# A change to a kernel

A Trainium2 kernel in raw Bass. Each change is traced through the code before it is run; then its result is given, and at the end why.

## The inputs

From the reference program:

~~~python
kernel_name = 'mk_seq_preln_d1_jaxref_r8_da3bb0'
~~~

The reference program's inputs, by name, type and shape:

~~~text
L0_attn_x: float32 [8, 512, 128]
L0_attn_Wq: float32 [128, 128]
L0_attn_bq: float32 [128]
L0_attn_Wk: float32 [128, 128]
L0_attn_bk: float32 [128]
L0_attn_Wv: float32 [128, 128]
L0_attn_bv: float32 [128]
L0_attn_Wo: float32 [128, 128]
L0_attn_bo: float32 [128]
L0_ffn_Wg_s: float32 [256, 128]
L0_ffn_Wu_s: float32 [256, 128]
L0_ffn_Wd_s: float32 [128, 256]
L0_ffn_Wg: float32 [8, 256, 128]
L0_ffn_Wu: float32 [8, 256, 128]
L0_ffn_Wd: float32 [8, 128, 256]
L0_ffn_Wr: float32 [8, 128]
L0_ffn_rb: float32 [8]
~~~

## The kernel

This version passes the check below. Parts that the changes do not touch are left out, as marked.

~~~python
from contextlib import ExitStack
import numpy as np
import concourse.bass as bass
from concourse import mybir
ALU = mybir.AluOpType
ACT = mybir.ActivationFunctionType
F32 = mybir.dt.float32
F16 = mybir.dt.float16
U32 = mybir.dt.uint32
P = 128
ROWS, SEQ, DM = 8, 512, 128
HEADS, DK = 16, 8
GROUPS, PER = 4, 4
TT = SEQ // P
EXP, HID, CH = 9, 256, 2
ROUTED = EXP - 1
PAD = ROUTED + 6
EPS = 1e-5
GRID = 256.0
MAGIC = 1.5 * 2.0 ** 31
KSCALE = 16.0
QSCALE = (GRID / KSCALE) * 30.0 / (np.sqrt(DK) * 2.0 * np.pi)
SIN_SCALE = -float(np.nextafter(np.float32(2.0 * np.pi / GRID), np.float32(0.0)))
XSCALE, WSCALE = 256.0, 64.0
UNSCALE = 1.0 / (XSCALE * WSCALE)
# ... lines 26 to 42 stand in the diff
SROUNDS = [u - VROUNDS[u] for u in range(HALVES + 1)]
def sine_attention_moe_kernel(nc, x, wq, bq, wk, bk, wv, bv, wo, bo, wgu, wd, wr, rb, ident, out):
    with ExitStack() as ctx:
        def sb(name, shape, dt=F32):
            return ctx.enter_context(nc.sbuf_tensor(name, shape, dt))
# ... lines 48 to 51 left out
        score = [ps(f"score{i}", [P, 2, SEQ]) for i in range(2)]
        o_ps = ps("o_ps", [P, SEQ])
        g_ps = ps("g_ps", [P, SEQ])
        u_ps = ps("u_ps", [P, SEQ])
        d_ps = ps("d_ps", [P, SEQ])
# ... lines 57 to 63 left out
        wgu_hi = sb("wgu_hi", [P, EXP * 2 * HID], F16)
        wgu_lo = sb("wgu_lo", [P, EXP * 2 * HID], F16)
        wd_s = sb("wd_s", [P, EXP, CH, DM])
        wq_s, wk_s, wv_s, wo_s, id_s = (sb(n, [P, DM]) for n in ("wq_s", "wk_s", "wv_s", "wo_s", "id_s"))
        bv_s, bo_s = sb("bv_s", [P, DM]), sb("bo_s", [P, DM])
        bq_s, bk_s, bqs, bks = (sb(n, [P, 1]) for n in ("bq_s", "bk_s", "bqs", "bks"))
        wr_s, rb_s = sb("wr_s", [P, ROUTED]), sb("rb_s", [P, ROUTED])
        stats = [sb(f"stats{i}", [P, TT, 6]) for i in range(2)]
        mv = [sb(f"mv{i}", [P, TT, 2]) for i in range(2)]
        var_eps = [sb(f"var_eps{i}", [P, TT]) for i in range(2)]
        rstd = [sb(f"rstd{i}", [P, TT]) for i in range(2)]
        xn = [sb(f"xn{i}", [P, TT, DM]) for i in range(2)]
        turn_v, turn_p = sb("turn_v", [P, 1]), sb("turn_p", [P, 1])
        minus_half = sb("minus_half", [P, TT])
        xn_t = sb("xn_t", [P, SEQ])
        qf, kf = sb("qf", [P, SEQ]), sb("kf", [P, SEQ])
# ... lines 80 to 86 stand in the diff
        acc = sb("acc", [P, TT, DM])
        logit, tanh_z = sb("logit", [P, TT, ROUTED]), sb("tanh_z", [P, TT, ROUTED])
        prob, rest = sb("prob", [P, TT, PAD]), sb("rest", [P, TT, PAD])
        top8, wanted = sb("top8", [P, TT, 8]), sb("wanted", [P, TT, 8])
        weight = sb("weight", [P, TT, ROUTED])
        q_dram = nc.dram_tensor("q_parts", (2 * P, SEQ), F16, kind="Internal").ap()
        k_dram = nc.dram_tensor("k_parts", (2 * P, SEQ), F16, kind="Internal").ap()
        ld_x0, ld_x, ld_id, ld_wqk, ld_wv, ld_small, ld_wo, ld_gu, ld_r = (
            sem(n) for n in ("ld_x0", "ld_x", "ld_id", "ld_wqk", "ld_wv", "ld_small", "ld_wo", "ld_gu", "ld_r"))
# ... lines 96 to 98 left out
        weights_split = sem("weights_split")
# ... lines 100 to 106 left out
        xt1_done, xt_ready = sem("xt1_done"), sem("xt_ready")
        q_done, k_done, v_done = sem("q_done"), sem("k_done"), sem("v_done")
        qf_ready, kf_ready, v_ready = sem("qf_ready"), sem("kf_ready"), sem("v_ready")
        q_hi_ready, k_hi_ready = sem("q_hi_ready"), sem("k_hi_ready")
        q_split, k_split = sem("q_split"), sem("k_split")
        q_stored, k_stored = sem("q_stored"), sem("k_stored")
# ... lines 113 to 118 left out
        o_ready, y_done, x1_done = sem("o_ready"), sem("y_done"), sem("x1_done")
        xt2_done, x2_ready, x2_hi_ready, x2_lo_ready = (sem(n) for n in ("xt2_done", "x2_ready", "x2_hi_ready", "x2_lo_ready"))
        r_done, logit_ready, tanh_ready = sem("r_done"), sem("logit_ready"), sem("tanh_ready")
        prob_ready, top_ready, wanted_ready, rest_ready, weight_ready = (
            sem(n) for n in ("prob_ready", "top_ready", "wanted_ready", "rest_ready", "weight_ready"))
        gate_done, up_done, gate_ready, hid_ready, down_done = (
            sem(n) for n in ("gate_done", "up_done", "gate_ready", "hid_ready", "down_done"))
        scaled_ready = sem("scaled_ready")
        acc_added = sem("acc_added")
        acc_free = sem("acc_free")
        def x_row(b):
            return x_all[:, bass.ds(b * (TT * DM), TT * DM)]
        def x_tile(b, t):
            return x_all[:, bass.ds(b * (TT * DM) + t * DM, DM)]
# ... lines 133 to 145 stand in the diff
            x_tiles = x.rearrange("b (t p) d -> p b t d", p=P)
            out_rows = out.rearrange("b (t p) d -> b p t d", p=P)
            sync.dma_start(x_row(0).rearrange("p (t d) -> p t d", t=TT), x_tiles[:, 0]).then_inc(ld_x0, 16)
            sync.dma_start(wq_s[:, :], wq).then_inc(ld_wqk, 16)
            sync.dma_start(wk_s[:, :], wk).then_inc(ld_wqk, 16)
            sync.dma_start(wv_s[:, :], wv).then_inc(ld_wv, 16)
            for b in range(1, ROWS):
                sync.dma_start(x_all[:, b * TT * DM:(b + 1) * TT * DM].rearrange("p (t d) -> p t d", t=TT),
                               x_tiles[:, b]).then_inc(ld_x, 16)
            sync.dma_start(wgu_f[:, :].rearrange("p (e c) -> p e c", e=EXP),
                           wgu.rearrange("e p c -> p e c")).then_inc(ld_gu, 16)
            sync.dma_start(wo_s[:, :], wo).then_inc(ld_wo, 16)
            sync.dma_start(wd_s[:, :, :, :], wd.rearrange("e (c p) n -> p e c n", p=P)).then_inc(acc_free, 16)
            def spread(split_count, stored_count, par, name, split, stored_, loaded, dram):
                sync.wait_ge(split, split_count)
# ... lines 161 to 165 left out
                for g in range(4):
                    if name == "q":
                        sync.dma_start(queries[par][32 * g:32 * g + 32, :, :], whole[g // 2]).then_inc(loaded, 16)
                    else:
                        for a in range(PER):
                            r = 32 * g + DK * a
                            sync.dma_start(keys[par][r:r + DK, a::PER, :], rows[g % 2, a]).then_inc(loaded, 16)
            def prepare(n, par, first):
                split_count, stored_count = held(sync, n + 1), held(sync, n * 32 + 32)
                spread(split_count, stored_count, par, "q", q_split, q_stored, q_loaded, q_dram)
                if first:
                    sync.wait_ge(zero_k, 1)
                spread(split_count, stored_count, par, "k", k_split, k_stored, k_loaded, k_dram)
            def store(j):
                row, count = held(sync, j), held(sync, j * ROUTED + ROUTED)
                sync.wait_ge(acc_added, count)
# ... lines 182 to 194 stand in the diff
                sync.wait_ge(q_stored, 32 * ROWS)
                sync.wait_ge(k_stored, 32 * ROWS)
            steps(sync, prologue, step, epilogue)
        @block.tensor
        def _(pe):
            def transposes(n, which, bank):
                pe.wait_ge(xn_ready[which], n + 1)
# ... lines 202 to 219 stand in the diff
                j, kt, pair = u // 2 // TT, u // 2 % TT, u % 2
                if u == 0:
                    pe.wait_ge(q_loaded, b * 64 + 64)
                    pe.wait_ge(k_loaded, b * 256 + 256)
                if not (first and u < 2):
                    pe.wait_ge(reduced, b * HALVES + u - 1)
                for i in range(2):
                    mm = pe.matmul(score[u % 2][:, i, :], keys[par][:, j * PER + 2 * pair + i, kt * P:(kt + 1) * P],
                                   queries[par][:, j, :], start=True, stop=True)
                mm.then_inc(scored, 1)
            def sum_values(b, par, k, first):
                j, kt = k // TT, k % TT
                pe.wait_ge(sined, b * HALVES + 2 * k + 2)
                if k == 0:
                    pe.wait_ge(v_ready, b + 1)
                    if not first:
                        pe.wait_ge(o_ready, b)
                for a in range(PER):
                    h = (j * PER + a) * 32
# ... lines 239 to 277 stand in the diff
                                   start=(c == 0 and t == 0), stop=(c == CH - 1 and t == TT - 1),
                                   skip_group_check=True)
# ... lines 280 to 332 stand in the diff
            act.dma_start(id_s[:, :], ident).then_inc(ld_id, 16)
            act.dma_start(bq_s[:, :], bq).then_inc(ld_small, 16)
            act.dma_start(bk_s[:, :], bk).then_inc(ld_small, 16)
            act.dma_start(bv_s[:, :], bv.partition_broadcast(P)).then_inc(ld_small, 16)
            act.dma_start(bo_s[:, :], bo.partition_broadcast(P)).then_inc(ld_small, 16)
            act.dma_start(rb_s[:, :], rb.partition_broadcast(P)).then_inc(ld_small, 16)
            act.dma_start(wr_s[:, :], wr).then_inc(ld_r, 16)
            def copy_xt(n, first):
# ... lines 341 to 357 stand in the diff
            def sine(b, u, first):
                k = u // 2
                act.wait_ge(reduced, b * HALVES + u + 1)
                if not (first and k < 2):
                    act.wait_ge(summed, b * UNITS + k - 1)
                act.activation(attn[k % 2][:, 2 * (u % 2):2 * (u % 2) + 2, :], phase[u % 4][:, :, :], ACT.Sin,
                               scale=SIN_SCALE).then_inc(sined, 1)
# ... lines 365 to 374 stand in the diff
            def silu(j, p):
                act.wait_ge(gate_done, j * PIECES + p + 1)
                if p >= 2:
                    act.wait_ge(hid_ready, j * PIECES + p - 1)
                act.activation(gate[p % 2][:, :], g_ps[:, :], ACT.Silu, scale=UNSCALE).then_inc(gate_ready, 1)
            def prologue():
                act.preload_act_table(ACT.Silu)
                act.wait_ge(ld_small, 80)
                act.activation(bqs[:, :], bq_s[:, :], ACT.Copy, scale=float(QSCALE)).then_inc(bias_ready, 1)
                act.activation(bks[:, :], bk_s[:, :], ACT.Copy, scale=KSCALE).then_inc(bias_ready, 1)
                act.wait_ge(bias_ready, 2)
# ... lines 386 to 423 stand in the diff
            def turn_after(signal, count):
                dve.wait_ge(signal, count)
                dve.memset(turn_v[:, :], 0.0)
            def norm_stats(n, which):
                for t in range(TT):
                    ins = dve.bn_stats(stats[which][:, t, :], x_tile(n, t))
                ins.then_inc(stats_done[which], 1)
                turn_after(stats_done[which], n + 1)
                for t in range(TT):
                    ins = dve.bn_aggr(mv[which][:, t, :], stats[which][:, t, :])
                ins.then_inc(mv_done[which], 1)
                dve.wait_ge(mv_done[which], n + 1)
                dve.tensor_scalar(var_eps[which][:, :], mv[which][:, :, 1], EPS, None, ALU.add).then_inc(var_ready[which], 1)
            def norm_apply(n, which, first):
                dve.wait_ge(rstd_ready[which], n + 1)
                if which == 0 and not first:
                    dve.wait_ge(xt1_done, n)
                for t in range(TT):
                    ins = dve.tensor_scalar(xn[which][:, t, :], x_tile(n, t), mv[which][:, t, 0:1],
                                            rstd[which][:, t:t + 1], ALU.subtract, ALU.mult)
                ins.then_inc(xn_ready[which], 1)
# ... lines 445 to 451 stand in the diff
                    ins = dve.tensor_tensor(dst, src, bias, ALU.add)
                ins.then_inc(v_ready, 1)
            def round_turns(b, u, first):
                dve.wait_ge(scored, b * HALVES + u + 1)
                if not (first and u < 4):
                    dve.wait_ge(sined, b * HALVES + u - 3)
                dve.tensor_scalar(phase[u % 4][:, :, :], score[u % 2][:, :, :], MAGIC, None, ALU.add).then_inc(rounded_v, 1)
            def reduce_turns(b, u):
                if round_on_vector(u):
                    dve.wait_ge(rounded_v, b * VROUNDS[HALVES] + VROUNDS[u] + 1)
                else:
                    dve.wait_ge(rounded_s, b * SROUNDS[HALVES] + SROUNDS[u] + 1)
                dve.scalar_tensor_tensor(out=phase[u % 4][:, :, :], in0=phase[u % 4][:, :, :], scalar=MAGIC,
                                         in1=score[u % 2][:, :, :], op0=ALU.subtract, op1=ALU.subtract).then_inc(reduced, 1)
            def residual(j):
                dve.wait_ge(y_done, j + 1)
# ... lines 468 to 480 stand in the diff
                dve.tensor_scalar(prob[:, :, 0:ROUTED], tanh_z[:, :, :], 0.5, 0.5, ALU.mult, ALU.add).then_inc(prob_ready, 1)
                turn_after(prob_ready, j + 1)
                for t in range(TT):
                    ins = dve.max(top8[:, t, :], prob[:, t, 0:ROUTED])
# ... lines 485 to 488 left out
                for t in range(TT):
# ... lines 490 to 492 left out
                dve.tensor_tensor(weight[:, :, :], prob[:, :, 0:ROUTED], rest[:, :, 0:ROUTED], ALU.subtract).then_inc(weight_ready, 1)
            def hidden(j, p):
                dve.wait_ge(up_done, j * PIECES + p + 1)
                dve.wait_ge(gate_ready, j * PIECES + p + 1)
                if p >= 2:
                    dve.wait_ge(down_done, j * PIECES + p - 1)
                dve.scalar_tensor_tensor(out=hid[p % 2][:, :], in0=u_ps[:, :], scalar=UNSCALE, in1=gate[p % 2][:, :],
                                         op0=ALU.mult, op1=ALU.mult).then_inc(hid_ready, 1)
            def weigh(j, e):
                dve.wait_ge(down_done, j * PIECES + CH * (e + 1))
                d = d_ps[:, :].rearrange("p (t n) -> p t n", t=TT)
                if e == 0:
                    dve.wait_ge(acc_free, j * 16 + 16)
                    dve.tensor_tensor(acc[:, :, :].rearrange("p t n -> p (t n)"), d_ps[:, :], x_row(j), ALU.add).then_inc(scaled_ready, 1)
                    return
                if e > 2:
                    dve.wait_ge(acc_added, j * ROUTED + e - 2)
                if e == 1:
# ... lines 511 to 522 stand in the diff
                norm_stats(0, 0)
                norm_apply(0, 0, True)
# ... lines 525 to 567 stand in the diff
            def inv_sqrt(n, which):
                pool.wait_ge(var_ready[which], n + 1)
                pool.tensor_tensor(rstd[which][:, :], var_eps[which][:, :], minus_half[:, :], ALU.pow).then_inc(rstd_ready[which], 1)
            def add_bo(n):
                pool.wait_ge(xn_ready[0], n + 1)
                row = x_row(n).rearrange("p (t d) -> p t d", t=TT)
                pool.tensor_tensor(row, row, bo_s[:, :].unsqueeze(1).broadcast_to([P, TT, DM]), ALU.add).then_inc(res_ready, 1)
            def split(n, name, full, ready, hi_ready, done, stored_, first):
                pool.wait_ge(ready, n + 1)
                if not first:
                    pool.wait_ge(stored_, n * 32)
                pool.tensor_tensor(turn_p[:, :], minus_half[:, 0:1], minus_half[:, 0:1], ALU.add)
# ... lines 580 to 596 stand in the diff
                pool.memset(prob[:, :, :], -1.0)
                pool.memset(vals[0][:, :, :], 0.0)
                pool.memset(vals[1][:, :, :], 0.0)
# ... lines 600 to 602 left out
                prepare(0, True)
                pool.wait_ge(ld_gu, 16)
                pool.tensor_scalar(wgu_f[:, :], wgu_f[:, :], WSCALE, 1.0, ALU.mult, ALU.mult).then_inc(split_step, 1)
                pool.wait_ge(split_step, 1)
# ... lines 607 to 626 stand in the diff
    import concourse.bacc as _bacc
    from concourse.bass_utils import run_bass_kernel_spmd as _run
    order = np.arange(DM).reshape(PER, GROUPS, DK).transpose(1, 0, 2).reshape(-1)
    gate = np.concatenate([np.asarray(L0_ffn_Wg_s)[None], np.asarray(L0_ffn_Wg)]).transpose(0, 2, 1)
    up = np.concatenate([np.asarray(L0_ffn_Wu_s)[None], np.asarray(L0_ffn_Wu)]).transpose(0, 2, 1)
    down = np.concatenate([np.asarray(L0_ffn_Wd_s)[None], np.asarray(L0_ffn_Wd)]).transpose(0, 2, 1)
# ... lines 633 to 648 left out
~~~

## The check

Each version is built for the chip and then run in the instruction-level simulator with its race detector on. The run must end, and the outputs must be finite and agree with the reference within bounds. A version can fail by a data race, a semaphore race, a deadlock, NaN or inf, wrong values, a read of memory that it has not written, or a refusal by the build. The simulator fills memory that was never written with NaN and refuses most reads of bytes that still belong to an earlier tile. The race detector takes semaphore waits and drains, with what follows from them, as order. Queue order serves between TensorE's matmuls and transposes, except in the row-tile case below; on another engine it does not order a compute instruction's write after an earlier compute instruction's read, whatever the distance. It also counts as data races, when nothing orders them, two engines on one PSUM bank and 32-partition quadrant, reads included; two matmuls from different row tiles of one tiling mode into one bank and quadrant; and two Pool instructions in which different Q7 cores both read or both write the same 16 partitions, the cores being counted from each operand's start partition. A wait on an engine's compute instruction covers its earlier compute instructions. Most reads of SBUF or PSUM bytes last written under another tensor's name are refused, padding included.

## Change 1, to the kernel above

~~~diff
--- before.py
+++ after.py
@@ -26,17 +26,25 @@
 HALVES = 2 * GROUPS * TT
 UNITS = HALVES // 2
 PIECES = EXP * CH
-S_COPYO, S_OUT, S_RES = 2, 3, 4
+LAG = 4
+S_COPYO, S_OUT, S_RES = 3, 3, 4
 S_APPLY2, S_XT2, S_COPYX2 = 6, 7, 8
-S_ROUTE, S_LOGIT, S_TANH, S_TOP = 9, 10, 11, 12
+S_ROUTE, S_LOGIT, S_TANH, S_TOP = 9, 10, 11, 13
 S_LN1, S_APPLY1 = 0, 2
-S_XT1, S_COPYX1, S_Q, S_COPYQ, S_K, S_COPYK, S_V, S_COPYV = 3, 4, 5, 6, 7, 8, 9, 10
-S_FFN = 11
+S_XT1, S_COPYX1, S_Q, S_COPYQ, S_K, S_COPYK, S_V, S_COPYV = 3, 4, 6, 7, 8, 9, 10, 11
+S_FFN, FIRST_PIECES = 13, 13
+LATE = {0: 13, 1: 14, 2: 15, 5: 16, 12: 17}
+LATE_SLOT = {p: s for s, p in LATE.items()}
 def piece_slot(p):
-    return S_FFN + (p * (HALVES - 2 - S_FFN)) // (PIECES - 1)
-PIECES_AT = [[p for p in range(PIECES) if piece_slot(p) == s] for s in range(HALVES)]
-DOWN_AT = [[p for p in range(PIECES) if (piece_slot(p + 1) if p + 1 < PIECES else HALVES - 1) == s]
-           for s in range(HALVES)]
+    if p < FIRST_PIECES:
+        return S_FFN + (p * (HALVES - 1 - S_FFN)) // (FIRST_PIECES - 1)
+    return HALVES + LATE_SLOT[p]
+def down_slot(p):
+    return piece_slot(p + 1) if p + 1 < PIECES else piece_slot(p) + 1
+def pieces_at(which, s):
+    return [(back, p) for back in (2, 1) for p in range(PIECES) if which(p) == s + HALVES * (back - 1)]
+PIECES_AT = [pieces_at(piece_slot, s) for s in range(HALVES)]
+DOWN_AT = [pieces_at(down_slot, s) for s in range(HALVES)]
 def round_on_vector(u):
     return u % 4 == 3
 VROUNDS = [sum(round_on_vector(x) for x in range(u)) for u in range(HALVES + 1)]
@@ -80,7 +88,8 @@
         parts = {n: sb(n, [P, SEQ], F16) for n in ("q_hi", "q_lo", "k_hi", "k_lo")}
         o_t = sb("o_t", [P, SEQ])
         x2_t = sb("x2_t", [P, SEQ])
-        x2_hi, x2_lo = sb("x2_hi", [P, SEQ], F16), sb("x2_lo", [P, SEQ], F16)
+        x2_hi = [sb(f"x2_hi{i}", [P, SEQ], F16) for i in range(2)]
+        x2_lo = [sb(f"x2_lo{i}", [P, SEQ], F16) for i in range(2)]
         gate = [sb(f"gate{i}", [P, SEQ]) for i in range(2)]
         hid = [sb(f"hid{i}", [P, SEQ]) for i in range(2)]
         scaled = [sb(f"scaled{i}", [P, TT, DM]) for i in range(2)]
@@ -133,13 +142,25 @@
         block = ctx.enter_context(nc.Block())
         def held(eng, value):
             return value if isinstance(value, int) else eng.snap(value)
+        class Has:
+            def __init__(self, b):
+                loop = not isinstance(b, int)
+                self.first = not loop and b == 0
+                self.attend = loop or b < ROWS
+                self.next = loop or b + 1 < ROWS
+                self.prev = loop or 1 <= b
+                self.prev2 = loop or 2 <= b
+            def back(self, n):
+                return self.prev if n == 1 else self.prev2
         def steps(eng, prologue, step, epilogue):
             prologue()
-            step(0, 0, True, False)
-            with eng.Fori(0, (ROWS - 2) // 2) as i:
-                step(i * 2 + 1, 1, False, False)
-                step(i * 2 + 2, 0, False, False)
-            step(ROWS - 1, 1, False, True)
+            step(0, 0, Has(0))
+            step(1, 1, Has(1))
+            with eng.Fori(0, (ROWS - 4) // 2) as i:
+                step(i * 2 + 2, 0, Has(i))
+                step(i * 2 + 3, 1, Has(i))
+            for b in range(ROWS - 2, ROWS + 1):
+                step(b, b % 2, Has(b))
             epilogue()
         @block.sync
         def _(sync):
@@ -182,13 +203,13 @@
                 sync.dma_start(out_rows[bass.ds(row, 1)].rearrange("a p t d -> p (a t) d"), acc[:, :, :]).then_inc(acc_free, 16)
             def prologue():
                 prepare(0, 0, True)
-            def step(b, par, first, last):
-                if not last:
-                    if first:
+            def step(b, par, has):
+                if has.next:
+                    if has.first:
                         sync.wait_ge(consts, 1)
-                    prepare(b + 1, 1 - par, first)
-                if not first:
-                    store(b - 1)
+                    prepare(b + 1, 1 - par, has.first)
+                if has.prev2:
+                    store(b - 2)
             def epilogue():
                 store(ROWS - 1)
                 sync.wait_ge(acc_free, 16 * ROWS + 16)
@@ -202,18 +223,26 @@
                 for t in range(TT):
                     mm = pe.transpose(bank[:, t * P:(t + 1) * P], xn[which][:, t, :], id_s[:, :])
                 return mm
-            def xt1(n):
-                transposes(n, 0, d_ps).then_inc(xt1_done, 1)
-            def project_q(n):
+            def xt1(n, prev2):
+                if prev2:
+                    pe.wait_ge(hid_ready, (n - 3) * PIECES + LATE[2] + 1)
+                transposes(n, 0, u_ps).then_inc(xt1_done, 1)
+            def project_q(n, has):
                 pe.wait_ge(xt_ready, n + 1)
-                pe.matmul(d_ps[:, :], wq_s[:, :], xn_t[:, :], start=True, stop=True).then_inc(q_done, 1)
+                if has and has.prev2:
+                    pe.wait_ge(gate_ready, (n - 3) * PIECES + LATE[5] + 1)
+                elif has and has.prev:
+                    pe.wait_ge(x1_done, n - 1)
+                elif has:
+                    pe.wait_ge(v_ready, n)
+                pe.matmul(g_ps[:, :], wq_s[:, :], xn_t[:, :], start=True, stop=True).then_inc(q_done, 1)
             def project_k(n):
                 pe.wait_ge(qf_ready, n + 1)
-                pe.matmul(d_ps[:, :], wk_s[:, :], xn_t[:, :], start=True, stop=True).then_inc(k_done, 1)
+                pe.matmul(g_ps[:, :], wk_s[:, :], xn_t[:, :], start=True, stop=True).then_inc(k_done, 1)
             def project_v(n):
                 pe.wait_ge(kf_ready, n + 1)
                 for t in range(TT):
-                    mm = pe.matmul(d_ps[:, t * P:(t + 1) * P], xn_t[:, t * P:(t + 1) * P], wv_s[:, :],
+                    mm = pe.matmul(g_ps[:, t * P:(t + 1) * P], xn_t[:, t * P:(t + 1) * P], wv_s[:, :],
                                    start=True, stop=True)
                 mm.then_inc(v_done, 1)
             def scores(b, par, u, first):
@@ -239,39 +268,51 @@
                     mm = pe.matmul(o_ps[32 * a:32 * a + 32, :], vals[par][:, kt, h:h + 32], attn[k % 2][:, a, :],
                                    start=(k == 0), stop=(k == UNITS - 1))
                 mm.then_inc(summed, 1)
-            def project_out(j):
+            def project_out(j, prev2):
                 pe.wait_ge(o_ready, j + 1)
+                if prev2:
+                    pe.wait_ge(gate_ready, (j - 1) * PIECES + LATE[2] + 1)
+                else:
+                    pe.wait_ge(v_ready, j + 2)
                 for t in range(TT):
                     mm = pe.matmul(g_ps[:, t * P:(t + 1) * P], o_t[:, t * P:(t + 1) * P], wo_s[:, :],
                                    start=True, stop=True)
                 mm.then_inc(y_done, 1)
-            def xt2(j):
+            def xt2(j, prev2):
+                if prev2:
+                    pe.wait_ge(hid_ready, (j - 1) * PIECES + LATE[5] + 1)
                 transposes(j, 1, u_ps).then_inc(xt2_done, 1)
             def route(j):
                 pe.wait_ge(x2_ready, j + 1)
-                pe.wait_ge(x1_done, j + 1)
-                for t in range(TT):
-                    mm = pe.matmul(g_ps[:, t * ROUTED:(t + 1) * ROUTED], x2_t[:, t * P:(t + 1) * P], wr_s[:, :],
+                pe.wait_ge(x2_hi_ready, j + 1)
+                for t in range(TT):
+                    mm = pe.matmul(u_ps[:, t * ROUTED:(t + 1) * ROUTED], x2_t[:, t * P:(t + 1) * P], wr_s[:, :],
                                    start=True, stop=True)
                 mm.then_inc(r_done, 1)
-            def gate_up(j, p):
+            def gate_up(b, par, back, p, has):
+                j, x = b - back, (par + back) % 2
                 e, c = p // CH, p % CH
                 if p == 0:
                     pe.wait_ge(x2_lo_ready, j + 1)
-                    pe.wait_ge(logit_ready, j + 1)
+                if p == LATE[5] and has.prev:
+                    pe.wait_ge(x1_done, b)
+                    if has.next:
+                        pe.wait_ge(xt_ready, b + 2)
+                if has.prev and (p == LATE[12] or (p == 0 and not has.prev2)):
+                    pe.wait_ge(logit_ready, b)
+                    if has.next:
+                        pe.wait_ge(v_ready, b + 2)
                 for bank, off, free, done in ((g_ps, 0, gate_ready, gate_done), (u_ps, HID, hid_ready, up_done)):
-                    if p:
+                    if p or has.prev2:
                         pe.wait_ge(free, j * PIECES + p)
                     w = e * 2 * HID + off + c * P
-                    pe.matmul(bank[:, :], wgu_hi[:, w:w + P], x2_hi[:, :], start=True, stop=False)
-                    pe.matmul(bank[:, :], wgu_hi[:, w:w + P], x2_lo[:, :], start=False, stop=False)
-                    pe.matmul(bank[:, :], wgu_lo[:, w:w + P], x2_hi[:, :], start=False, stop=True).then_inc(done, 1)
-            def down(j, p, prepared):
+                    pe.matmul(bank[:, :], wgu_hi[:, w:w + P], x2_hi[x][:, :], start=True, stop=False)
+                    pe.matmul(bank[:, :], wgu_hi[:, w:w + P], x2_lo[x][:, :], start=False, stop=False)
+                    pe.matmul(bank[:, :], wgu_lo[:, w:w + P], x2_hi[x][:, :], start=False, stop=True).then_inc(done, 1)
+            def down(j, p, has):
                 e, c = p // CH, p % CH
                 pe.wait_ge(hid_ready, j * PIECES + p + 1)
-                if p == 0 and prepared:
-                    pe.wait_ge(v_ready, j + 3)
-                if c == 0 and e:
+                if c == 0 and (e or has.prev2):
                     pe.wait_ge(scaled_ready, j * EXP + e)
                 for t in range(TT):
                     mm = pe.matmul(d_ps[:, t * P:(t + 1) * P], hid[p % 2][:, t * P:(t + 1) * P], wd_s[:, e, c, :],
@@ -280,53 +321,56 @@
                 mm.then_inc(down_done, 1)
             def prologue():
                 pe.wait_ge(ld_id, 16)
-                xt1(0)
+                xt1(0, False)
                 pe.wait_ge(ld_wqk, 32)
-                project_q(0)
+                project_q(0, None)
                 project_k(0)
                 pe.wait_ge(ld_wv, 16)
                 project_v(0)
-            def experts_slot(j, s, prepared):
-                for p in PIECES_AT[s]:
-                    gate_up(j, p)
-                for p in DOWN_AT[s]:
-                    down(j, p, prepared)
-            def step(b, par, first, last):
+            def experts(b, par, s, has):
+                for back, p in PIECES_AT[s]:
+                    if has.back(back):
+                        gate_up(b, par, back, p, has)
+            def downs(b, s, has):
+                for back, p in DOWN_AT[s]:
+                    if has.back(back):
+                        down(b - back, p, has)
+            def step(b, par, has):
+                if isinstance(b, int) and b == 1:
+                    for q in (ld_wo, acc_free, ld_r):
+                        pe.wait_ge(q, 16)
+                    pe.wait_ge(weights_split, 1)
                 for s in range(HALVES):
-                    scores(b, par, s, first)
-                    if s == 1 and not first:
-                        sum_values(b - 1, 1 - par, UNITS - 1, False)
-                    elif s % 2 and s > 1:
-                        sum_values(b, par, (s - 3) // 2, first)
-                    if s == S_OUT and not first:
-                        project_out(b - 1)
-                    if s == S_XT2 and not first:
-                        xt2(b - 1)
-                    if s == S_ROUTE and not first:
-                        route(b - 1)
-                    if not last:
+                    if has.attend:
+                        scores(b, par, s, has.first)
+                    experts(b, par, s, has)
+                    if s % 2 == 0 and s >= LAG and has.attend:
+                        sum_values(b, par, (s - LAG) // 2, has.first)
+                    if s % 2 == 0 and s < LAG and has.prev:
+                        sum_values(b - 1, 1 - par, UNITS + (s - LAG) // 2, False)
+                    downs(b, s, has)
+                    if has.prev:
+                        if s == S_OUT:
+                            project_out(b - 1, has.prev2)
+                        if s == S_XT2:
+                            xt2(b - 1, has.prev2)
+                        if s == S_ROUTE:
+                            route(b - 1)
+                    if has.next:
                         if s == S_XT1:
-                            xt1(b + 1)
+                            xt1(b + 1, has.prev2)
                         if s == S_Q:
-                            project_q(b + 1)
+                            project_q(b + 1, has)
                         if s == S_K:
                             project_k(b + 1)
                         if s == S_V:
                             project_v(b + 1)
-                    if not first:
-                        experts_slot(b - 1, s, not last)
-                if first:
-                    for q in (ld_wo, acc_free, ld_r):
-                        pe.wait_ge(q, 16)
-                    pe.wait_ge(weights_split, 1)
             def epilogue():
-                j = ROWS - 1
-                sum_values(j, 1, UNITS - 1, False)
-                project_out(j)
-                xt2(j)
-                route(j)
-                for s in range(S_FFN, HALVES):
-                    experts_slot(j, s, False)
+                b, has = ROWS + 1, Has(ROWS + 1)
+                has.prev = False
+                for s in range(S_FFN + 1):
+                    experts(b, b % 2, s, has)
+                    downs(b, s, has)
             steps(pe, prologue, step, epilogue)
         @block.scalar
         def _(act):
@@ -341,17 +385,17 @@
                 act.wait_ge(xt1_done, n + 1)
                 if not first:
                     act.wait_ge(v_done, n)
-                act.activation(xn_t[:, :], d_ps[:, :], ACT.Copy).then_inc(xt_ready, 1)
+                act.activation(xn_t[:, :], u_ps[:, :], ACT.Copy).then_inc(xt_ready, 1)
             def scale_q(n, first):
                 act.wait_ge(q_done, n + 1)
                 if not first:
                     act.wait_ge(q_split, n)
-                act.activation(qf[:, :], d_ps[:, :], ACT.Identity, bias=bqs[:, 0:1], scale=float(QSCALE)).then_inc(qf_ready, 1)
+                act.activation(qf[:, :], g_ps[:, :], ACT.Identity, bias=bqs[:, 0:1], scale=float(QSCALE)).then_inc(qf_ready, 1)
             def scale_k(n, first):
                 act.wait_ge(k_done, n + 1)
                 if not first:
                     act.wait_ge(k_split, n)
-                act.activation(kf[:, :], d_ps[:, :], ACT.Identity, bias=bks[:, 0:1], scale=KSCALE).then_inc(kf_ready, 1)
+                act.activation(kf[:, :], g_ps[:, :], ACT.Identity, bias=bks[:, 0:1], scale=KSCALE).then_inc(kf_ready, 1)
             def round_turns(b, u):
                 act.wait_ge(scored, b * HALVES + u + 1)
                 act.activation(phase[u % 4][:, :, :], score[u % 2][:, :, :], ACT.Copy, bias=MAGIC).then_inc(rounded_s, 1)
@@ -365,10 +409,10 @@
             def copy_o(j):
                 act.wait_ge(summed, j * UNITS + UNITS)
                 act.activation(o_t[:, :], o_ps[:, :], ACT.Copy).then_inc(o_ready, 1)
-            def copy_x2(j):
+            def copy_x2(j, x):
                 act.wait_ge(xt2_done, j + 1)
                 act.activation(x2_t[:, :], u_ps[:, :], ACT.Copy, scale=XSCALE).then_inc(x2_ready, 1)
-                act.activation(x2_hi[:, :], u_ps[:, :], ACT.Copy, scale=XSCALE).then_inc(x2_hi_ready, 1)
+                act.activation(x2_hi[x][:, :], u_ps[:, :], ACT.Copy, scale=XSCALE).then_inc(x2_hi_ready, 1)
             def tanh_half(j):
                 act.wait_ge(logit_ready, j + 1)
                 act.activation(tanh_z[:, :, :], logit[:, :, :], ACT.Tanh, scale=0.5).then_inc(tanh_ready, 1)
@@ -386,38 +430,38 @@
                 copy_xt(0, True)
                 scale_q(0, True)
                 scale_k(0, True)
-            def step(b, par, first, last):
+            def silus(b, s, has):
+                for back, p in PIECES_AT[s]:
+                    if has.back(back):
+                        silu(b - back, p)
+            def step(b, par, has):
                 for s in range(HALVES):
-                    if not round_on_vector(s):
+                    if has.attend and not round_on_vector(s):
                         round_turns(b, s)
-                    if s:
-                        sine(b, s - 1, first)
-                    elif not first:
+                    if s and has.attend:
+                        sine(b, s - 1, has.first)
+                    elif s == 0 and has.prev:
                         sine(b - 1, HALVES - 1, False)
-                    if s == S_COPYO and not first:
-                        copy_o(b - 1)
-                    if s == S_COPYX2 and not first:
-                        copy_x2(b - 1)
-                    if s == S_TANH and not first:
-                        tanh_half(b - 1)
-                    if not last:
+                    silus(b, s, has)
+                    if has.prev:
+                        if s == S_COPYO:
+                            copy_o(b - 1)
+                        if s == S_COPYX2:
+                            copy_x2(b - 1, 1 - par)
+                        if s == S_TANH:
+                            tanh_half(b - 1)
+                    if has.next:
                         if s == S_COPYX1:
                             copy_xt(b + 1, False)
                         if s == S_COPYQ:
                             scale_q(b + 1, False)
                         if s == S_COPYK:
                             scale_k(b + 1, False)
-                    if not first:
-                        for p in PIECES_AT[s]:
-                            silu(b - 1, p)
             def epilogue():
-                j = ROWS - 1
-                sine(j, HALVES - 1, False)
-                copy_o(j)
-                copy_x2(j)
-                tanh_half(j)
-                for p in range(PIECES):
-                    silu(j, p)
+                b, has = ROWS + 1, Has(ROWS + 1)
+                has.prev = False
+                for s in range(S_FFN + 1):
+                    silus(b, s, has)
             steps(act, prologue, step, epilogue)
         @block.vector
         def _(dve):
@@ -445,7 +489,7 @@
             def place_v(n, par):
                 dve.wait_ge(v_done, n + 1)
                 for t in range(TT):
-                    src = d_ps[:, t * P:(t + 1) * P].rearrange("p (a j d) -> p a j d", a=PER, j=GROUPS)
+                    src = g_ps[:, t * P:(t + 1) * P].rearrange("p (a j d) -> p a j d", a=PER, j=GROUPS)
                     bias = bv_s[:, :].rearrange("p (a j d) -> p a j d", a=PER, j=GROUPS)
                     base = vals[par][:, t, :]
                     dst = bass.AP(base.tensor, base.offset, [base.ap[0], [32, PER], [PER * 32 + DK, GROUPS], [1, DK]])
@@ -468,13 +512,13 @@
                 dve.wait_ge(res_ready, j + 1)
                 dve.tensor_tensor(x_row(j), g_ps[:, :], x_row(j), ALU.add).then_inc(x1_done, 1)
                 turn_after(x1_done, j + 1)
-            def split_x2(j):
+            def split_x2(j, x):
                 dve.wait_ge(x2_hi_ready, j + 1)
-                dve.tensor_tensor(x2_lo[:, :], x2_t[:, :], x2_hi[:, :], ALU.subtract).then_inc(x2_lo_ready, 1)
+                dve.tensor_tensor(x2_lo[x][:, :], x2_t[:, :], x2_hi[x][:, :], ALU.subtract).then_inc(x2_lo_ready, 1)
             def logits(j):
                 dve.wait_ge(r_done, j + 1)
                 bias = rb_s[:, :].unsqueeze(1).broadcast_to([P, TT, ROUTED])
-                dve.scalar_tensor_tensor(out=logit[:, :, :], in0=g_ps[:, 0:TT * ROUTED].rearrange("p (t e) -> p t e", t=TT),
+                dve.scalar_tensor_tensor(out=logit[:, :, :], in0=u_ps[:, 0:TT * ROUTED].rearrange("p (t e) -> p t e", t=TT),
                                          scalar=1.0 / XSCALE, in1=bias, op0=ALU.mult, op1=ALU.add).then_inc(logit_ready, 1)
             def top_two(j):
                 dve.wait_ge(tanh_ready, j + 1)
@@ -511,12 +555,13 @@
                     dve.wait_ge(weight_ready, j + 1)
                 w = weight[:, :, e - 1:e].broadcast_to([P, TT, DM])
                 dve.tensor_tensor(scaled[e % 2][:, :, :], d, w, ALU.mult).then_inc(scaled_ready, 1)
-            def experts_slot(j, s):
-                for p in PIECES_AT[s]:
-                    hidden(j, p)
-                for p in DOWN_AT[s]:
-                    if p % CH == CH - 1:
-                        weigh(j, p // CH)
+            def hiddens(b, s, has):
+                for back, p in PIECES_AT[s]:
+                    if has.back(back):
+                        hidden(b - back, p)
+                for back, p in DOWN_AT[s]:
+                    if has.back(back) and p % CH == CH - 1:
+                        weigh(b - back, p // CH)
             def prologue():
                 dve.memset(keys[0][:, :, :].rearrange("p h t -> p (h t)").bitcast(U32), 0).then_inc(zero_k, 1)
                 dve.wait_ge(ld_x0, 16)
@@ -525,43 +570,39 @@
                 dve.wait_ge(ld_small, 80)
                 dve.wait_ge(consts, 1)
                 place_v(0, 0)
-            def step(b, par, first, last):
-                if first:
+            def step(b, par, has):
+                if has.first:
                     dve.wait_ge(ld_x, 16 * (ROWS - 1))
                 for s in range(HALVES):
-                    if round_on_vector(s):
-                        round_turns(b, s, first)
-                    reduce_turns(b, s)
-                    if s == S_RES and not first:
-                        residual(b - 1)
-                        norm_stats(b - 1, 1)
-                    if s == S_APPLY2 and not first:
-                        norm_apply(b - 1, 1, False)
-                    if s == S_COPYX2 and not first:
-                        split_x2(b - 1)
-                    if s == S_LOGIT and not first:
-                        logits(b - 1)
-                    if s == S_TOP and not first:
-                        top_two(b - 1)
-                    if not last:
+                    if has.attend:
+                        if round_on_vector(s):
+                            round_turns(b, s, has.first)
+                        reduce_turns(b, s)
+                    hiddens(b, s, has)
+                    if has.prev:
+                        if s == S_RES:
+                            residual(b - 1)
+                            norm_stats(b - 1, 1)
+                        if s == S_APPLY2:
+                            norm_apply(b - 1, 1, False)
+                        if s == S_COPYX2:
+                            split_x2(b - 1, 1 - par)
+                        if s == S_LOGIT:
+                            logits(b - 1)
+                        if s == S_TOP:
+                            top_two(b - 1)
+                    if has.next:
                         if s == S_LN1:
                             norm_stats(b + 1, 0)
                         if s == S_APPLY1:
                             norm_apply(b + 1, 0, False)
                         if s == S_COPYV:
                             place_v(b + 1, 1 - par)
-                    if not first:
-                        experts_slot(b - 1, s)
             def epilogue():
-                j = ROWS - 1
-                residual(j)
-                norm_stats(j, 1)
-                norm_apply(j, 1, False)
-                split_x2(j)
-                logits(j)
-                top_two(j)
-                for s in range(S_FFN, HALVES):
-                    experts_slot(j, s)
+                b, has = ROWS + 1, Has(ROWS + 1)
+                has.prev = False
+                for s in range(S_FFN + 1):
+                    hiddens(b, s, has)
             steps(dve, prologue, step, epilogue)
         @block.gpsimd
         def _(pool):
@@ -580,17 +621,24 @@
                 pool.tensor_copy(parts[f"{name}_hi"][:, :], full[:, :]).then_inc(hi_ready, 1)
                 pool.wait_ge(hi_ready, n + 1)
                 pool.tensor_tensor(parts[f"{name}_lo"][:, :], full[:, :], parts[f"{name}_hi"][:, :], ALU.subtract).then_inc(done, 1)
+            def split_q(n, first):
+                split(n, "q", qf, qf_ready, q_hi_ready, q_split, q_stored, first)
+            def split_k(n, first):
+                split(n, "k", kf, kf_ready, k_hi_ready, k_split, k_stored, first)
             def prepare(n, first):
                 inv_sqrt(n, 0)
-                split(n, "q", qf, qf_ready, q_hi_ready, q_split, q_stored, first)
-                split(n, "k", kf, kf_ready, k_hi_ready, k_split, k_stored, first)
+                split_q(n, first)
+                split_k(n, first)
                 add_bo(n)
-            def add_experts(j):
-                for r in range(ROUTED):
-                    pool.wait_ge(scaled_ready, j * EXP + r + 2)
-                    if r:
-                        pool.wait_ge(acc_added, j * ROUTED + r)
-                    pool.tensor_tensor(acc[:, :, :], acc[:, :, :], scaled[(r + 1) % 2][:, :, :], ALU.add).then_inc(acc_added, 1)
+            def add_experts(b, s, has):
+                for back, p in DOWN_AT[s]:
+                    e, j = p // CH, b - back
+                    if not has.back(back) or p % CH != CH - 1 or e == 0:
+                        continue
+                    pool.wait_ge(scaled_ready, j * EXP + e + 1)
+                    if e > 1:
+                        pool.wait_ge(acc_added, j * ROUTED + e - 1)
+                    pool.tensor_tensor(acc[:, :, :], acc[:, :, :], scaled[e % 2][:, :, :], ALU.add).then_inc(acc_added, 1)
             def prologue():
                 pool.memset(minus_half[:, :], -0.5)
                 pool.memset(wanted[:, :, :], -1.0)
@@ -607,20 +655,24 @@
                 pool.tensor_copy(wgu_hi[:, :], wgu_f[:, :]).then_inc(split_step, 1)
                 pool.wait_ge(split_step, 2)
                 pool.tensor_tensor(wgu_lo[:, :], wgu_f[:, :], wgu_hi[:, :], ALU.subtract).then_inc(weights_split, 1)
-            def step(b, par, first, last):
-                if not last:
-                    inv_sqrt(b + 1, 0)
-                if not first:
-                    inv_sqrt(b - 1, 1)
-                if not last:
-                    split(b + 1, "q", qf, qf_ready, q_hi_ready, q_split, q_stored, False)
-                    split(b + 1, "k", kf, kf_ready, k_hi_ready, k_split, k_stored, False)
-                    add_bo(b + 1)
-                if not first:
-                    add_experts(b - 1)
+            def step(b, par, has):
+                for s in range(HALVES):
+                    add_experts(b, s, has)
+                    if has.prev and s == S_RES:
+                        inv_sqrt(b - 1, 1)
+                    if has.next:
+                        if s == S_LN1:
+                            inv_sqrt(b + 1, 0)
+                        if s == S_COPYQ:
+                            split_q(b + 1, False)
+                        if s == S_COPYK:
+                            split_k(b + 1, False)
+                            add_bo(b + 1)
             def epilogue():
-                inv_sqrt(ROWS - 1, 1)
-                add_experts(ROWS - 1)
+                b, has = ROWS + 1, Has(ROWS + 1)
+                has.prev = False
+                for s in range(S_FFN + 1):
+                    add_experts(b, s, has)
             steps(pool, prologue, step, epilogue)
 def kernel(L0_attn_x, L0_attn_Wq, L0_attn_bq, L0_attn_Wk, L0_attn_bk, L0_attn_Wv, L0_attn_bv, L0_attn_Wo, L0_attn_bo,
            L0_ffn_Wg_s, L0_ffn_Wu_s, L0_ffn_Wd_s, L0_ffn_Wg, L0_ffn_Wu, L0_ffn_Wd, L0_ffn_Wr, L0_ffn_rb):
~~~

### Trace

1. Hunks in order.
- Constants: LAG 4, new slots, LATE pieces, `pieces_at` returning (back, p).
- `x2_hi` and `x2_lo` get two buffers.
- `Has` and `steps`: steps 0, 1, a loop over 2..5, then 6, 7, 8, plus an epilogue.
- Sync: `store(b - 2)`.
- PE: xt1 moves to u_ps, q/k/v to g_ps, route to u_ps; new waits; d_ps serves only `down`; `sum_values` moves to even slots.
- ACT, DVE: sources follow, work is spread by slot.
- Pool: `add_experts` by slot, splits at S_COPYQ and S_COPYK.

2. Slot tables. HALVES=32, PIECES=18. `13 + p*18//12` gives p0..p12 at 13,14,16,17,19,20,22,23,25,26,28,29,31. The late pieces p13..p17 go to 32,33,34,37,44. Downs: p0 at 14, p11 at 31, p12 at 32, p15 at 37, p16 at 44, p17 at 45. In step b, row b-2 therefore occupies slots 0..13 and row b-1 slots 13..31. Piece order per row is monotone, and at slot 13 only p0 of the newer row and down 17 of the older meet. Every row gets 18 pieces; row 7 ends in the epilogue (b=9, `prev` False, slots 0..13). Stores cover 0..6 in steps 2..8 and 7 in the epilogue; acc_free ends at 16+128=144.

3. g_ps in a middle step. p13, p14, p15 each wait gate_ready for the former piece. `project_out` waits `(j - 1) * PIECES + LATE[2] + 1` = (b-2)*18+16, the silu of p15. p16 at slot 5 waits x1_done b, the residual's read. `project_q` waits gate_ready (b-2)*18+17. k waits qf_ready, v waits kf_ready, p17 at slot 12 waits v_ready b+2. p0 waits gate_ready j*18. Each writer follows its reader.

4. u_ps likewise. xt1 at slot 3 waits hid_ready (b-2)*18+16. p16 waits xt_ready b+2. xt2 at 7 waits hid_ready of p16. route waits x2_ready and x2_hi_ready, so both ACT reads are over. p17 waits logit_ready b. No two engines share the bank unordered.

5. First trips. Step 0: `project_q(1)` waits v_ready 1; xt1(1) follows the xt_ready wait of `project_q(0)`. Step 1: `project_out(0)` waits v_ready 2; `project_q(2)` waits x1_done 1; xt2(0) follows xt_ready 3; p0 at slot 13 waits logit_ready 1 and v_ready 3. Steps 7 and 8: no next row, so xt_ready and v_ready are not needed; p16 still waits x1_done and p17 logit_ready.

6. Does a row's p0 or p1 overwrite hid still being read? `hidden` waits down_done only for p>=2. hid[0] was read by down 16 at PE slot 12, before gate_up p0 at slot 13; the wait on up_done covers earlier PE instructions. hid[1] was read by down 17 at slot 13, before gate_up p1 at 14. Closed by `dve.wait_ge(up_done, ...)`.

7. The same for gate[]. silu p0 writes gate[0], read by hidden p16; PE waited hid_ready j*18+17 in p17 before p0's gate_done. silu p1 writes gate[1], read by hidden p17; PE waited hid_ready j*18 in p0's up half, thanks to `if p or has.prev2`. Ordered.

8. weight is single. weigh(b-2, 8) reads it at DVE slot 13, and `top_two(b-1)` writes it in that slot. `hiddens` is called first, and inside, `turn_after(prob_ready, j + 1)` waits on a DVE instruction later than the weigh, so the read is covered before the write. weigh(b-1, 1) comes at slot 19 behind weight_ready.

9. x2 parity: copy writes index 1-par for row b-1; gate_up reads `(par + back) % 2`, giving 1-par for back 1 and par for back 2; the epilogue gives 1 for row 7. The buffer's former reader, row b-3, ended in step b-1, ahead of xt2_done. x2_t's readers, route and split_x2 of the former row, also lie behind xt2_done, the DVE one through xn_ready[1].

10. phase: ACT `round_turns(u)` overwrites what sine(u-4) read on ACT, where queue order does not serve. With LAG 4, is it still ordered? u odd on ACT: PE at slot u-1 ran sum k=(u-5)/2, waiting sined u-3, which includes sine u-4, before scores(u). u=1: slot 0's sum k=14 of the former row waits sined 30, including sine 29. u even: the sum at slot u-2 waits only sined u-4, one short. Yet scores(u) waits reduced through u-2, which waits rounded_s of ACT round(u-2) at slot u-2, later on ACT than sine(u-4) at slot u-3. A wait covers earlier instructions, so this holds too.

11. attn and o_ps. sine(2k) at ACT slot 2k+1 waits for sum k-2 at PE slot 2k; no cycle. Last sums k=14, 15 sit at slots 0 and 2; copy_o at ACT slot 3; k=0 at slot 4 waits o_ready b. o_t's former reader precedes summed on PE. vals[1-par] is rewritten at slot 11 behind v_done, later than those sums.

12. d_ps, scaled, acc. Down e=0 waits scaled_ready j*9, all former weighs. weigh(j,0) waits acc_free j*16+16, hence the store of j-1 and all adds, so scaled[1] and scaled[0] are free as well. Pool: e=1 follows scaled_ready j*9+2; e>1 waits acc_added j*8+e-1.

13. Deadlock. Sync's prepare(b+1) needs Pool slot 9; store(b-2) needs Pool slot 13; DVE waits for it at slot 16. Pool slot 0 rstd precedes DVE slot 2; Pool slot 4 precedes DVE slot 6; PE slot 7 follows. PE slot 3 waits ACT slot 3's copy_o, which waits PE slot 2. PE 12 waits DVE 10 and 11. ACT tanh at 11 follows logits at 10. Every wait points to an earlier slot or an earlier stage of the same slot.

14. tanh_z, logit, rstd, mv and xn[0]: each rewrite lies behind logit_ready, tanh_ready, var_ready, stats_done or xt1_done as before. The spread loads' omitted lines are untouched by the diff. Growth is 2 KiB per partition. Operands keep their kinds; Pool touches no PSUM.

15. Weighing: no fault found. The riskiest new access is the slot-13 write of weight beside weigh 8, closed by `turn_after(prob_ready, j + 1)`; next is phase at even u, closed by the reduced and rounded_s chain. The forecast is that the version passes.

Verdict before the run: it passes the check (chance of passing: 85 in 100).

### Result

The version passed the check.

## Why change 1 passed

A near version deadlocked:

~~~text
DeadlockException: Deadlock detected!
simulate(): machine quiescent with 5 timeline(s) still parked — deadlock:
  The program has branches, so an instruction said to be still to come may never run.
  Core 0: PE is stuck at I-3313 (EventSemaphore, just before kernel.py:309): x1_done (Sem149) is 8 and must be >= 9. Everything found on this core that adds to it has run; DVE I-6685 (TensorTensor, kernel.py:513) is the last in program order.
[cut]
~~~

From that version to this one:

~~~diff
--- before.py
+++ after.py
@@ -295,9 +295,9 @@
                 if p == 0:
                     pe.wait_ge(x2_lo_ready, j + 1)
-                if p == LATE[5]:
+                if p == LATE[5] and has.prev:
                     pe.wait_ge(x1_done, b)
                     if has.next:
                         pe.wait_ge(xt_ready, b + 2)
-                if p == LATE[12] or (p == 0 and not has.prev2):
+                if has.prev and (p == LATE[12] or (p == 0 and not has.prev2)):
                     pe.wait_ge(logit_ready, b)
                     if has.next:
@@ -369,5 +369,5 @@
                 b, has = ROWS + 1, Has(ROWS + 1)
                 has.prev = False
-                for s in range(S_FFN):
+                for s in range(S_FFN + 1):
                     experts(b, b % 2, s, has)
                     downs(b, s, has)
@@ -461,5 +461,5 @@
                 b, has = ROWS + 1, Has(ROWS + 1)
                 has.prev = False
-                for s in range(S_FFN):
+                for s in range(S_FFN + 1):
                     silus(b, s, has)
             steps(act, prologue, step, epilogue)
@@ -602,5 +602,5 @@
                 b, has = ROWS + 1, Has(ROWS + 1)
                 has.prev = False
-                for s in range(S_FFN):
+                for s in range(S_FFN + 1):
                     hiddens(b, s, has)
             steps(dve, prologue, step, epilogue)
@@ -672,5 +672,5 @@
                 b, has = ROWS + 1, Has(ROWS + 1)
                 has.prev = False
-                for s in range(S_FFN):
+                for s in range(S_FFN + 1):
                     add_experts(b, s, has)
             steps(pool, prologue, step, epilogue)
~~~

The place most easily broken is the epilogue, which runs `b, has = ROWS + 1, Has(ROWS + 1)`, so b is 9, with `has.prev = False`. There row 7 still issues p13 to p17, and `gate_up` compares p16 with `LATE[5]`. Its `pe.wait_ge(x1_done, b)` would ask for 9, but `residual(b - 1)` runs only in steps 1 to 8, eight increments.

The near version had no `has.prev` on that test. Its message says exactly this: PE stuck, "x1_done (Sem149) is 8 and must be >= 9", with every increment spent. The version here tests `if p == LATE[5] and has.prev:`. Skipping is safe, since no `project_out` or `residual` follows row 7, and the ordinary `free` waits still guard `g_ps` and `u_ps`.

The same guard covers p17, whose `logit_ready` wait would also need 9 of 8 (not run). The near version's `range(S_FFN)` stopped at slot 12. Down 17 sits at slot 45, that is slot 13 of the epilogue; without it the last `weigh` and Pool add are missing and `store(ROWS - 1)` would wait for 64 with 63 (not run). `range(S_FFN + 1)` reaches it.

The rule, from the code and the message: a wait must not exceed the increments the program makes.

On a chip. No chip run of this version is shown, and a pass in the simulator leaves that open.

The trace in hindsight. The forecast was right. Step 2's slot tables carry most of it: they place down 17 in the epilogue's slot 13 and count all 18 pieces of row 7. Steps 3 to 5 tie the writers of `g_ps` and `u_ps` to their readers.

The gap is in steps 5 and 13. Step 5 checks the waits of p16 and p17 for steps 7 and 8 but stops before b=9, where only `has.prev` removes waits for 9. Step 13's "Every wait points to an earlier slot" was not tried there.

Step 14 leans on left-out lines for the spread loads and names waits for `logit`, `rstd`, `mv` and others without running them. The pass settles these for the simulator, along with the `weight` and `phase` doubts.

To carry over. When a software pipeline is stretched by a stage and its tail reuses the step's helpers with a row index past the end, recount every wait that depends on that index against the total increments, and check that the tail's slot range includes the last consumer.
